# A change to a kernel

A Trainium2 kernel in raw Bass. Each change is traced through the code before it is run; then its result is given, and at the end why.

## The kernel

This version passes the check below.

~~~python
from contextlib import ExitStack
import numpy as np
import concourse.bass as bass
from concourse import mybir
F32 = mybir.dt.float32
F32R = mybir.dt.float32r
ALU = mybir.AluOpType
ACT = mybir.ActivationFunctionType
P = 128
NF = 27
BATCH, DENSE, H1, H2 = 2048, 16, 512, 256
NC = BATCH // P
NPAIR = NF * (NF - 1) // 2
SHIFTS = NPAIR // NF
FIRST_SHIFTS = -(-P // NF)
TAIL = NPAIR + DENSE + 1
KT = -(-TAIL // P)
KLAST = TAIL - (KT - 1) * P
NK = NF + KT
NT = NK + H2 * (H1 // P) // H1
GROUP = 4
NG = -(-NF // GROUP)
FP = 32
Q = P // FP
QUADS = P // (Q * Q)
SLOTS = 9
DW = NF + SHIFTS
AHEAD = 6
FETCHED = NF - 1
FETCH_FROM = 1
FETCH_BUFFERS = 2
FETCHES = NC // 2 - FETCH_FROM
IDS_AT_ONCE = 16
LAST_BUFFER = (FETCHES - 1) % FETCH_BUFFERS
LAST_FILL = {2: 18, 3: 19, 5: 20, 6: 21}
LAST_GROUPS = {1: 1, 3: 2, 6: 3}
STAGE = 4
def features(g):
    return range(g * GROUP, min((g + 1) * GROUP, NF))
def mlp_tower(nc, t, out):
    ids = t["ids"].rearrange("(c p) f -> c p f", p=P)
    dense = t["dense_ctx"].rearrange("(c t j) d -> c j t d", t=FP, j=Q)
    with ExitStack() as ctx:
        def sb(name, shape, dt=F32):
            return ctx.enter_context(nc.sbuf_tensor(name, shape, dt))
        def psum(name, shape):
            return ctx.enter_context(nc.psum_tensor(name, shape, F32))
        def sem(name):
            return ctx.enter_context(nc.semaphore(name))
        w1h = sb("w1_high", [P, NK, H1], F32R)
        w1l = sb("w1_low", [P, NK, H1], F32R)
        xs = [sb(f"x_split{i}", [P, 2, P, FP], F32R) for i in range(2)]
        rows = sb("rows", [P, SLOTS, P])
        AW = NF * FP
        arena = sb("arena", [P, AW + DW * DW])
        w_stage = arena[:, 0:STAGE * H1].rearrange("p (s n) -> p s n", s=STAGE)
        d_feat = arena[:, 0:NF * FP].rearrange("p (g t) -> p g t", t=FP)
        d_samp = arena[:, AW:AW + DW * DW].rearrange("p (g f) -> p g f", f=DW)
        below = bass.AP(d_samp.tensor, d_samp.offset + DW, [list(d_samp.ap[0]), [DW, SHIFTS], [DW + 1, NF]])
        above = bass.AP(d_samp.tensor, d_samp.offset + 1, [list(d_samp.ap[0]), [1, SHIFTS], [DW + 1, NF]])
        h1 = arena[:, AW:AW + H1]
        packed = sb("packed", [P, KT * P])
        th = sb("turned_high", [P, H1 // P, P], F32R)
        tl = sb("turned_low", [P, H1 // P, P], F32R)
        w2h = sb("w2_high", [P, H1 // P, H2], F32R)
        w2l = sb("w2_low", [P, H1 // P, H2], F32R)
        b2 = sb("b2", [P, H2])
        w3 = sb("w3", [P, H2])
        ident = sb("ident", [P, P])
        fetched = sb("fetched_rows", [P, FETCH_BUFFERS, P])
        fetch_ids = sb("fetch_ids", [FETCHES, P], t["ids"].dtype)
        idx = [sb(f"idx{i}", [P, NF], t["ids"].dtype) for i in range(2)]
        y = sb("y", [P, NC])
        yt = arena[0:NC, AW:AW + P]
        acc0_xt = psum("acc0_x_turned", [P, 2, H1])
        acc = [acc0_xt[:, 0, :], psum("acc1", [P, H1])]
        xt = acc0_xt[:, 1, :].rearrange("p (f b) -> p f b", b=P)
        gram = [psum(f"gram{i}", [P, Q, 2, P]) for i in range(2)]
        w_whole = [gram[s // 2][:, s % 2 * (Q // 2):(s % 2 + 1) * (Q // 2), :, :].rearrange("p i h b -> p (i h b)")
                   for s in range(STAGE)]
        last_gram = gram + [acc0_xt[:, :, :].rearrange("p a (i u b) -> p (a i) u b", u=2, b=P)]
        misc = psum("misc", [P, H1])
        spare = gram[0][:, 0:2, :, :].rearrange("p i u b -> p (i u) b")
        misc_turn = misc[:, :].rearrange("p (k b) -> p k b", b=P)
        gathered = [sem(f"gathered{s}") for s in range(SLOTS)]
        idx_in = [sem(f"idx_in{i}") for i in range(2)]
        w_in = [sem(f"w_in{s}") for s in range(STAGE)]
        w_high, w_low = sem("w_high"), sem("w_low")
        whole_act, whole_dve = sem("whole_act"), sem("whole_dve")
        ident_in, consts_in, cleared = sem("ident_in"), sem("consts_in"), sem("cleared")
        pack_first, pair_first, pair_first_high = sem("pack_first"), sem("pair_first"), sem("pair_first_high")
        relu_first, h1_first, h1_first_high = sem("relu_first"), sem("h1_first"), sem("h1_first_high")
        fetch_ids_in, fetched_done = sem("fetch_ids_in"), sem("fetched_done")
        fetched_rows = [sem(f"fetched_rows{n}") for n in range(FETCHES)]
        dense_in, slots_freed = sem("dense_in"), sem("slots_freed")
        x_turned, x_high, x_low = sem("x_turned"), sem("x_high"), sem("x_low")
        gram_done, gram_read = sem("gram_done"), sem("gram_read")
        gram_half = sem("gram_half")
        d_turned, widened, below_read, pack_done = sem("d_turned"), sem("widened"), sem("below_read"), sem("pack_done")
        pair_turned, pair_high, pair_low = sem("pair_turned"), sem("pair_high"), sem("pair_low")
        acc_done, h1_done = sem("acc_done"), sem("h1_done")
        h1_turned, h1t_high, h1t_low = sem("h1_turned"), sem("h1t_high"), sem("h1t_low")
        fc2_done, h2_done, y_done = sem("fc2_done"), sem("h2_done"), sem("y_done")
        y_turned, y_copied, stored = sem("y_turned"), sem("y_copied"), sem("stored")
        CONSTS = 2 * 16
        def tile_rows(k):
            return KLAST if k == NK - 1 else P
        def weights_before(g):
            return range((g - 1) * GROUP + AHEAD if g else 0, min(g * GROUP + AHEAD, NT))
        def whole_by_dve(k):
            return k % STAGE == STAGE - 1
        def wait_whole(engine, k):
            if whole_by_dve(k):
                engine.wait_ge(whole_dve, k // STAGE + 1)
            else:
                engine.wait_ge(whole_act, k - k // STAGE + 1)
        def split_tile(k):
            n = tile_rows(k)
            if k < NK:
                return w1h[0:n, k, :], w1l[0:n, k, :]
            ks = slice((k - NK) * (H1 // H2), (k - NK + 1) * (H1 // H2))
            return [w[:, ks, :].rearrange("p k n -> p (k n)") for w in (w2h, w2l)]
        def slot_of(par, f):
            n = par * NF + f
            return n % SLOTS, n // SLOTS
        USES = 2 * NF // SLOTS
        block = ctx.enter_context(nc.Block())
        @block.sync
        def _(sp):
            def fetch(n):
                if n >= FETCH_BUFFERS:
                    earlier = 2 * (n - FETCH_BUFFERS + FETCH_FROM) + 1
                    sp.wait_ge(x_turned, (earlier + 1) * NF)
                for r in range(0, P, IDS_AT_ONCE):
                    _, rows_of = nc.values_load_multi_w_load_instructions(
                        fetch_ids[n:n + 1, r:r + IDS_AT_ONCE], engines=[mybir.EngineType.SP],
                        min_val=0, max_val=t[f"tbl_{FETCHED}"].shape[0] - 1,
                        skip_runtime_bounds_check_because="ids are row numbers of their tables")
                    for i, row in enumerate(rows_of):
                        sp.dma_start(fetched[r + i:r + i + 1, n % FETCH_BUFFERS, :],
                                     t[f"tbl_{FETCHED}"][bass.ds(row, 1), :]).then_inc(fetched_rows[n], 16)
                sp.wait_ge(fetched_rows[n], 16 * P)
                sp.sem_inc(fetched_done, 1)
            sp.dma_start(idx[0][:, :], ids[0]).then_inc(idx_in[0], 16)
            sp.dma_start(ident[:, :], t["ident"]).then_inc(ident_in, 16)
            sp.dma_start(idx[1][:, :], ids[1]).then_inc(idx_in[1], 16)
            w2_tiles = t["W_top2"].rearrange("(t k p) n -> t p k n", p=P, k=H1 // H2)
            for k in range(NT):
                n, stage, a = tile_rows(k), w_stage[:, k % STAGE], (k - NF) * P
                if k >= STAGE:
                    sp.wait_ge(w_high, k - STAGE + 1)
                    wait_whole(sp, k - STAGE)
                if k < NF:
                    sp.dma_start(stage, t["w1"][k * P:(k + 1) * P]).then_inc(w_in[k % STAGE], 16)
                elif k < NK:
                    sp.dma_start(stage[0:n], t["w1_tail"][a:a + n]).then_inc(w_in[k % STAGE], 16)
                else:
                    sp.dma_start(stage.rearrange("p (k n) -> p k n", n=H2), w2_tiles[k - NK]).then_inc(w_in[k % STAGE], 16)
            sp.dma_start(b2[:, :], t["b_top2"].to_broadcast([P, H2])).then_inc(consts_in, 16)
            sp.dma_start(w3[:, :], t["W_top3"].to_broadcast([P, H2])).then_inc(consts_in, 16)
            odd = t["ids"].rearrange("(m s p) f -> m s p f", s=2, p=P)
            sp.dma_start(fetch_ids[:, :], odd[FETCH_FROM:, 1, :, FETCHED],
                         allow_slow_non_contiguous=True).then_inc(fetch_ids_in, 16)
            sp.wait_ge(fetch_ids_in, 16)
            for n in range(FETCHES):
                fetch(n)
            sp.wait_ge(y_copied, 1)
            sp.dma_start(out.rearrange("(c p) o -> c (p o)", p=P), yt).then_inc(stored, 16)
            sp.wait_ge(stored, 16)
        @block.gpsimd
        def _(pool):
            def gathers(m, par, first=False, but=()):
                pool.wait_ge(idx_in[par], 16 * (m + 1))
                for f in range(NF):
                    slot, _ = slot_of(par, f)
                    n = par * NF + f - SLOTS
                    if n >= 0 or not first:
                        pool.wait_ge(x_turned, m * (2 * NF) + n + 1)
                    if not first:
                        pool.sem_inc(slots_freed, 1)
                    if f in but:
                        continue
                    nc.gpsimd.indirect_dma_start(
                        rows[:, slot, :], None, t[f"tbl_{f}"],
                        bass.IndirectOffsetOnAxis(ap=idx[par][:, f:f + 1], axis=0),
                    ).then_inc(gathered[slot], 16)
            for par in range(2):
                gathers(0, par, first=True)
            with pool.Fori(FETCH_FROM, NC // 2) as m:
                gathers(m, 0)
                gathers(m, 1, but=(FETCHED,))
        @block.tensor
        def _(pe):
            def turn(m, par, f, buffer=None):
                slot, use = slot_of(par, f)
                source = rows[:, slot, :]
                if buffer is not None and par == 1 and f == FETCHED:
                    pe.wait_ge(fetched_done, m - FETCH_FROM + 1)
                    source = fetched[:, buffer, :]
                elif buffer is not None and slot == slot_of(1, FETCHED)[0]:
                    pe.wait_ge(gathered[slot], (m * (USES - 1) + FETCH_FROM + use + 1) * 16)
                else:
                    pe.wait_ge(gathered[slot], (m * USES + use + 1) * 16)
                if f % GROUP == 0 and not (isinstance(m, int) and m == 0 and par == 0 and f == 0):
                    pe.wait_ge(x_low, (m * 2 + par) * NG + f // GROUP)
                nc.tensor.transpose(xt[:, f % GROUP, :], source, ident[:, :]).then_inc(x_turned, 1)
            def turn_group(m, par, g, buffer=None):
                for f in features(g):
                    turn(m, par, f, buffer)
            def fc1(m, par, fs, first=False):
                for f in fs:
                    if f == 0 and not first:
                        pe.wait_ge(h1_done, m * 2 + par - 1)
                    if f % GROUP == 0:
                        pe.wait_ge(x_low, (m * 2 + par) * NG + f // GROUP + 1)
                    if first and par == 0:
                        pe.wait_ge(w_low, f + 1)
                    xh, xl = xs[par][:, 0, :, f], xs[par][:, 1, :, f]
                    nc.tensor.matmul(acc[par][:, :], xh, w1h[:, f, :], start=f == 0, stop=False)
                    nc.tensor.matmul(acc[par][:, :], xh, w1l[:, f, :], start=False, stop=False)
                    nc.tensor.matmul(acc[par][:, :], xl, w1h[:, f, :], start=False, stop=False)
            def grams(m, par, q, banks=gram):
                if isinstance(m, int) and m == 0 and par == 0 and q < 2:
                    pe.wait_ge(cleared, 1)
                    pe.wait_ge(w_low, NT)
                elif len(banks) == 2:
                    pe.wait_ge(gram_read, (m * 2 + par) * QUADS + q - 1)
                else:
                    pe.wait_ge(gram_read, (m * 2 + par) * QUADS + max(q - 2, 0))
                for i in range(Q):
                    s = (q * Q + i) * Q
                    mm = nc.tensor.matmul(banks[q % len(banks)][:, i, :, :], xs[par][:, 0, s:s + Q, :],
                                          xs[par][:, :, s:s + Q, :], start=True, stop=True)
                mm.then_inc(gram_done, 1)
            def turn_pairs(m, par, c):
                pe.wait_ge(pack_done, c + 1)
                pe.wait_ge(dense_in, (c + 1) * (Q * 16))
                if not (isinstance(c, int) and c == 0):
                    pe.wait_ge(y_done, c)
                for k in range(KT):
                    tr = nc.tensor.transpose(misc_turn[:, k, :], packed[:, k * P:(k + 1) * P], ident[:, :])
                tr.then_inc(pair_turned, 1)
            def fc1_pairs(m, par, c):
                pe.wait_ge(pair_high, c + 1)
                if isinstance(c, int) and c == 0:
                    pe.wait_ge(w_low, NK)
                size = [P] * (KT - 1) + [KLAST]
                for k, n in enumerate(size):
                    nc.tensor.matmul(acc[par][:, :], th[0:n, k, :], w1h[0:n, NF + k, :], start=False, stop=False)
                    nc.tensor.matmul(acc[par][:, :], th[0:n, k, :], w1l[0:n, NF + k, :], start=False, stop=False)
                pe.wait_ge(pair_low, c + 1)
                for k, n in enumerate(size):
                    mm = nc.tensor.matmul(acc[par][:, :], tl[0:n, k, :], w1h[0:n, NF + k, :],
                                          start=False, stop=k == KT - 1)
                mm.then_inc(acc_done, 1)
            def turn_h1(c):
                pe.wait_ge(h1_done, c + 1)
                for k in range(H1 // P):
                    tr = nc.tensor.transpose(misc_turn[:, k, :], h1[:, k * P:(k + 1) * P], ident[:, :])
                tr.then_inc(h1_turned, 1)
            def fc2(c, bank=misc):
                pe.wait_ge(h1t_high, c + 1)
                if bank is misc:
                    pe.wait_ge(h1t_low, c + 1)
                if isinstance(c, int) and c == 0:
                    pe.wait_ge(w_low, NT)
                for k in range(H1 // P):
                    nc.tensor.matmul(bank[:, 0:H2], th[:, k, :], w2h[:, k, :], start=k == 0, stop=False)
                    nc.tensor.matmul(bank[:, 0:H2], th[:, k, :], w2l[:, k, :], start=False, stop=False)
                if bank is not misc:
                    pe.wait_ge(h1t_low, c + 1)
                for k in range(H1 // P):
                    mm = nc.tensor.matmul(bank[:, 0:H2], tl[:, k, :], w2h[:, k, :], start=False, stop=k == H1 // P - 1)
                mm.then_inc(fc2_done, 1)
            def last_pairs(m, par, c):
                pe.wait_ge(pack_first, 1)
                nc.tensor.transpose(xt[:, 0, :], packed[:, 0:P], ident[:, :]).then_inc(pair_first, 1)
                pe.wait_ge(pack_done, c + 1)
                pe.wait_ge(dense_in, (c + 1) * (Q * 16))
                for k in range(1, KT):
                    tr = nc.tensor.transpose(spare[:, k, :], packed[:, k * P:(k + 1) * P], ident[:, :])
                tr.then_inc(pair_turned, 1)
                fc1(m, par, [NF - 1])
                size = [P] * (KT - 1) + [KLAST]
                for k, n in enumerate(size):
                    if k == 0:
                        pe.wait_ge(pair_first_high, 1)
                    elif k == 1:
                        pe.wait_ge(pair_high, c + 1)
                    nc.tensor.matmul(acc[par][:, :], th[0:n, k, :], w1h[0:n, NF + k, :], start=False, stop=False)
                    nc.tensor.matmul(acc[par][:, :], th[0:n, k, :], w1l[0:n, NF + k, :], start=False, stop=False)
                pe.wait_ge(pair_low, c + 1)
                for k, n in enumerate(size):
                    mm = nc.tensor.matmul(acc[par][:, :], tl[0:n, k, :], w1h[0:n, NF + k, :],
                                          start=False, stop=k == KT - 1)
                mm.then_inc(acc_done, 1)
            def last_fc2(c, bank):
                half = H1 // P // 2
                bank = bank[:, 0:H2]
                pe.wait_ge(h1_done, c)
                nc.tensor.matmul(bank, ident[:, :], b2[:, :], start=True, stop=False)
                pe.wait_ge(relu_first, 1)
                for k in range(half):
                    tr = nc.tensor.transpose(xt[:, k, :], h1[:, k * P:(k + 1) * P], ident[:, :])
                tr.then_inc(h1_first, 1)
                pe.wait_ge(h1_done, c + 1)
                for k in range(half, 2 * half):
                    tr = nc.tensor.transpose(spare[:, k, :], h1[:, k * P:(k + 1) * P], ident[:, :])
                tr.then_inc(h1_turned, 1)
                for k in range(2 * half):
                    if k == 0:
                        pe.wait_ge(h1_first_high, 1)
                    elif k == half:
                        pe.wait_ge(h1t_high, c + 1)
                    nc.tensor.matmul(bank, th[:, k, :], w2h[:, k, :], start=False, stop=False)
                    nc.tensor.matmul(bank, th[:, k, :], w2l[:, k, :], start=False, stop=False)
                pe.wait_ge(h1t_low, c + 1)
                for k in range(2 * half):
                    mm = nc.tensor.matmul(bank, tl[:, k, :], w2h[:, k, :], start=False, stop=k == 2 * half - 1)
                mm.then_inc(fc2_done, 1)
            def before(m, par):
                return (m, 0) if par else (m - 1, 1)
            def chunk(m, par, first=False, buffer=None):
                c = 2 * m + par
                pm, pp = before(m, par)
                for g in range(NG):
                    fs = features(g)
                    if g == 0 and not first:
                        turn_h1(c - 2)
                    if g < QUADS // 2:
                        grams(pm, pp, 2 * g)
                    ahead = (m, par, g + 1) if g + 1 < NG else (m, 1, 0) if par == 0 else (m + 1, 0, 0)
                    part = len(fs) - 2
                    if g >= QUADS // 2:
                        fc1(m, par, fs[:1], first)
                        turn_group(*ahead, buffer)
                        fc1(m, par, fs[1:part], first)
                    else:
                        fc1(m, par, fs[:part], first)
                    if g == 6:
                        fc1_pairs(pm, pp, c - 1)
                    if g < QUADS // 2:
                        turn_group(*ahead, buffer)
                    if g < QUADS // 2:
                        grams(pm, pp, 2 * g + 1)
                    if g == 1 and not first:
                        fc2(c - 2)
                    fc1(m, par, fs[part:], first)
                    if g == 5:
                        turn_pairs(pm, pp, c - 1)
            def first_chunk():
                turn_group(0, 0, 0)
                for g in range(NG):
                    fs, ahead = list(features(g)), list(features(g + 1)) if g + 1 < NG else []
                    for f in ahead[:2]:
                        turn(0, 0, f)
                    fc1(0, 0, fs[:1], first=True)
                    for f in ahead[2:]:
                        turn(0, 0, f)
                    fc1(0, 0, fs[1:], first=True)
                turn_group(0, 1, 0)
            def last_chunk():
                m, c = NC // 2 - 1, NC - 1
                turn_h1(c - 2)
                for q in range(QUADS):
                    grams(m, 0, q)
                    fc1(m, 1, [q])
                    if q in LAST_GROUPS:
                        turn_group(m, 1, LAST_GROUPS[q], buffer=LAST_BUFFER)
                    if q == 2:
                        fc2(c - 2)
                fc1(m, 1, [8, 9])
                turn_group(m, 1, 4, buffer=LAST_BUFFER)
                fc1(m, 1, [10, 11, 12])
                turn_pairs(m, 0, c - 1)
                fc1(m, 1, [13, 14, 15])
                turn_group(m, 1, 5, buffer=LAST_BUFFER)
                fc1_pairs(m, 0, c - 1)
                turn_group(m, 1, 6, buffer=LAST_BUFFER)
                fc1(m, 1, [16])
                turn_h1(c - 1)
                fc1(m, 1, [17])
                pe.wait_ge(x_low, NC * NG)
                for q in range(QUADS):
                    grams(m, 1, q, last_gram)
                    if q == 1:
                        fc2(c - 1)
                    if q in LAST_FILL:
                        fc1(m, 1, [LAST_FILL[q]])
                fc1(m, 1, [22, 23, 24, 25])
                last_pairs(m, 1, c)
                last_fc2(c, acc[0])
            pe.wait_ge(ident_in, 16)
            first_chunk()
            chunk(0, 1, first=True)
            with pe.Fori(0, (FETCHES - 1) // FETCH_BUFFERS) as k:
                for buffer in range(FETCH_BUFFERS):
                    for par in range(2):
                        chunk(k * FETCH_BUFFERS + (FETCH_FROM + buffer), par, buffer=buffer)
            chunk(NC // 2 - 1, 0, buffer=LAST_BUFFER)
            last_chunk()
            pe.wait_ge(y_done, NC)
            nc.tensor.transpose(misc[0:NC, 0:P], y[:, :], ident[:, :]).then_inc(y_turned, 1)
        @block.scalar
        def _(act):
            def load_ids(par, c):
                act.wait_ge(x_turned, (c - 1) * NF)
                act.dma_start(idx[par][:, :], ids[c]).then_inc(idx_in[par], 16)
            def load_dense(c):
                for j in range(Q):
                    act.dma_start(packed[FP * j:FP * j + FP, NPAIR:NPAIR + DENSE],
                                  dense[c, j]).then_inc(dense_in, 16)
            def high(m, par, g):
                n = len(features(g))
                a = g * GROUP
                act.wait_ge(x_turned, (m * 2 + par) * NF + a + n)
                nc.scalar.copy(xs[par][:, 0, :, a:a + n], xt[:, 0:n, :].rearrange("p f s -> p s f")).then_inc(x_high, 1)
            def w_split(k):
                n = tile_rows(k)
                act.wait_ge(w_in[k % STAGE], 16 * (k // STAGE + 1))
                if not whole_by_dve(k):
                    if k >= STAGE:
                        act.wait_ge(w_low, k - STAGE + 1)
                    nc.scalar.copy(w_whole[k % STAGE][0:n], w_stage[0:n, k % STAGE, :]).then_inc(whole_act, 1)
                nc.scalar.copy(split_tile(k)[0], w_stage[0:tile_rows(k), k % STAGE, :]).then_inc(w_high, 1)
            def half_high(c, q, banks=gram):
                act.wait_ge(gram_done, c * QUADS + q + 1)
                if q == 0:
                    if isinstance(c, int) and c == 0:
                        act.wait_ge(w_low, NT)
                    else:
                        act.wait_ge(d_turned, 2 * c)
                for j in range(Q):
                    a = FP * j
                    d = d_feat[a:a + FP, :, q * Q:(q + 1) * Q]
                    nc.scalar.mul(d, banks[q % len(banks)][a:a + FP, :, 0, a:a + NF].rearrange("p t g -> p g t"), 0.5).then_inc(gram_half, 1)
            def widen(c, last=False):
                act.wait_ge(d_turned, 2 * c + 1)
                nc.scalar.copy(d_samp[:, 0:NF, NF:DW], d_samp[:, 0:NF, 0:SHIFTS]).then_inc(widened, 1)
                if not last:
                    act.wait_ge(d_turned, 2 * (c + 1))
                    if not (isinstance(c, int) and c == 0):
                        act.wait_ge(y_done, c)
                    nc.scalar.copy(misc[:, 0:NPAIR].rearrange("p (k f) -> p k f", f=NF), below).then_inc(below_read, 1)
            def pairs_high(c):
                act.wait_ge(pair_turned, c + 1)
                nc.scalar.copy(th[:, 0:KT, :].rearrange("p k (t j) -> p k t j", j=Q),
                               misc_turn[:, 0:KT, :].rearrange("p k (j t) -> p k t j", j=Q)).then_inc(pair_high, 1)
            def relu1(par, c):
                act.wait_ge(acc_done, c + 1)
                nc.scalar.activation(h1, acc[par][:, :], ACT.Relu).then_inc(h1_done, 1)
            def h1_copy(c):
                act.wait_ge(h1_turned, c + 1)
                nc.scalar.copy(th[:, :, :], misc_turn).then_inc(h1t_high, 1)
            def last_pairs_high(c):
                act.wait_ge(pair_first, 1)
                one, rest = slice(0, 1), slice(1, KT)
                nc.scalar.copy(th[:, one, :].rearrange("p k (t j) -> p k t j", j=Q),
                               xt[:, one, :].rearrange("p k (j t) -> p k t j", j=Q)).then_inc(pair_first_high, 1)
                act.wait_ge(pair_turned, c + 1)
                nc.scalar.copy(th[:, rest, :].rearrange("p k (t j) -> p k t j", j=Q),
                               spare[:, rest, :].rearrange("p k (j t) -> p k t j", j=Q)).then_inc(pair_high, 1)
            def last_h1(par, c):
                half = H1 // 2
                act.wait_ge(acc_done, c + 1)
                nc.scalar.activation(h1[:, 0:half], acc[par][:, 0:half], ACT.Relu).then_inc(relu_first, 1)
                nc.scalar.activation(h1[:, half:H1], acc[par][:, half:H1], ACT.Relu).then_inc(h1_done, 1)
                half = H1 // P // 2
                act.wait_ge(h1_first, 1)
                nc.scalar.copy(th[:, 0:half, :], xt[:, 0:half, :]).then_inc(h1_first_high, 1)
                act.wait_ge(h1_turned, c + 1)
                nc.scalar.copy(th[:, half:2 * half, :], spare[:, half:2 * half, :]).then_inc(h1t_high, 1)
            def chunk(m, par, first=False, last=False):
                c = 2 * m + par
                for g in range(NG):
                    if g == 0 and not first:
                        h1_copy(c - 2)
                    if g < QUADS // 2:
                        half_high(c - 1, 2 * g)
                    high(*((m, par, g + 1) if g + 1 < NG else (m, 1, 0) if par == 0 else (m + 1, 0, 0)))
                    if g < QUADS // 2:
                        half_high(c - 1, 2 * g + 1)
                    if g == 4:
                        widen(c - 1)
                    if g == 5:
                        pairs_high(c - 1)
                        load_dense(c)
                        if not last:
                            load_ids(par, c + 2)
                    if g == 6:
                        relu1(1 - par, c - 1)
            def first_chunk():
                act.wait_ge(cleared, 1)
                load_dense(0)
                for g in range(NG + 1):
                    for k in weights_before(g):
                        w_split(k)
                    high(*((0, 0, g) if g < NG else (0, 1, 0)))
                load_ids(0, 2)
            def last_chunk():
                m, c = NC // 2 - 1, NC - 1
                h1_copy(c - 2)
                for q in range(QUADS):
                    half_high(c - 1, q)
                    if q in LAST_GROUPS:
                        high(m, 1, LAST_GROUPS[q])
                widen(c - 1)
                high(m, 1, 4)
                pairs_high(c - 1)
                load_dense(c)
                high(m, 1, 5)
                relu1(0, c - 1)
                high(m, 1, 6)
                h1_copy(c - 1)
                for q in range(QUADS):
                    half_high(c, q, last_gram)
                widen(c, last=True)
                last_pairs_high(c)
                last_h1(1, c)
            first_chunk()
            chunk(0, 1, first=True)
            with act.Fori(1, NC // 2 - 1) as m:
                for par in range(2):
                    chunk(m, par)
            chunk(NC // 2 - 1, 0, last=True)
            last_chunk()
        @block.vector
        def _(dve):
            def low(m, par, g):
                n = len(features(g))
                a = g * GROUP
                dve.wait_ge(x_high, (m * 2 + par) * NG + g + 1)
                nc.vector.tensor_tensor(xs[par][:, 1, :, a:a + n], xt[:, 0:n, :].rearrange("p f s -> p s f"),
                                        xs[par][:, 0, :, a:a + n].bitcast(F32),
                                        ALU.subtract).then_inc(x_low, 1)
            def w_split(k):
                n = tile_rows(k)
                if whole_by_dve(k):
                    dve.wait_ge(w_in[k % STAGE], 16 * (k // STAGE + 1))
                    if k >= STAGE:
                        dve.wait_ge(w_low, k - STAGE + 1)
                    nc.vector.tensor_copy(w_whole[k % STAGE][0:n], w_stage[0:n, k % STAGE, :]).then_inc(whole_dve, 1)
                wait_whole(dve, k)
                dve.wait_ge(w_high, k + 1)
                whole, (high, low_part) = w_whole[k % STAGE][0:n], split_tile(k)
                nc.vector.tensor_tensor(low_part, whole, high.bitcast(F32), ALU.subtract).then_inc(w_low, 1)
            def add_low(c, q, banks=gram):
                for j in range(Q):
                    a = FP * j
                    dve.wait_ge(gram_half, c * (QUADS * Q) + q * Q + j + 1)
                    d = d_feat[a:a + FP, :, q * Q:(q + 1) * Q]
                    ins = nc.vector.tensor_tensor(d, banks[q % len(banks)][a:a + FP, :, 1, a:a + NF].rearrange("p t g -> p g t"), d, ALU.add)
                ins.then_inc(gram_read, 1)
            def pack(c, last=False):
                dve.wait_ge(gram_read, (c + 1) * QUADS)
                if last:
                    dve.wait_ge(h1_turned, c)
                elif not (isinstance(c, int) and c == 0):
                    dve.wait_ge(h2_done, c)
                    dve.wait_ge(y_done, c)
                for a, n in ((0, NF), (NF, SHIFTS)):
                    nc.vector.transpose(d_samp[:, a:a + n, 0:FP], d_feat[:, 0:n, :]).then_inc(d_turned, 1)
                dve.wait_ge(d_turned, 2 * (c + 1))
                dve.wait_ge(widened, c + 1)
                if not (isinstance(c, int) and c == 0):
                    dve.wait_ge(pair_turned, c)
                pairs = packed[:, 0:NPAIR].rearrange("p (k f) -> p k f", f=NF)
                if last:
                    a, b = slice(0, FIRST_SHIFTS), slice(FIRST_SHIFTS, SHIFTS)
                    nc.vector.tensor_tensor(pairs[:, a, :], below[:, a, :], above[:, a, :], ALU.add).then_inc(pack_first, 1)
                    nc.vector.tensor_tensor(pairs[:, b, :], below[:, b, :], above[:, b, :], ALU.add).then_inc(pack_done, 1)
                    return
                dve.wait_ge(below_read, c + 1)
                copied = misc[:, 0:NPAIR].rearrange("p (k f) -> p k f", f=NF)
                nc.vector.tensor_tensor(pairs, copied, above, ALU.add).then_inc(pack_done, 1)
            def pairs_low(c):
                dve.wait_ge(pair_high, c + 1)
                nc.vector.tensor_tensor(tl[:, 0:KT, :].rearrange("p k (t j) -> p k t j", j=Q),
                                        misc_turn[:, 0:KT, :].rearrange("p k (j t) -> p k t j", j=Q),
                                        th[:, 0:KT, :].rearrange("p k (t j) -> p k t j", j=Q).bitcast(F32),
                                        ALU.subtract).then_inc(pair_low, 1)
            def h1_low(c):
                dve.wait_ge(h1t_high, c + 1)
                nc.vector.tensor_tensor(tl[:, :, :], misc_turn, th[:, :, :].bitcast(F32), ALU.subtract).then_inc(h1t_low, 1)
            def result(c, bank=misc):
                dve.wait_ge(fc2_done, c + 1)
                if isinstance(c, int) and c == 0:
                    dve.wait_ge(consts_in, CONSTS)
                h2 = bank[:, H2:2 * H2]
                nc.vector.tensor_tensor(h2, bank[:, 0:H2], b2[:, :], ALU.add).then_inc(h2_done, 1)
                dve.wait_ge(h2_done, c + 1)
                col = y[:, c:c + 1] if isinstance(c, int) else y[:, bass.ds(c, 1)]
                nc.vector.scalar_tensor_tensor(h2, h2, 0.0, w3[:, :], ALU.max, ALU.mult, accum_out=col).then_inc(y_done, 1)
            def last_pairs_low(c):
                for part, bank in ((slice(0, 1), xt), (slice(1, KT), spare)):
                    if part.start == 0:
                        dve.wait_ge(pair_first_high, 1)
                    else:
                        dve.wait_ge(pair_high, c + 1)
                    low_part = nc.vector.tensor_tensor(tl[:, part, :].rearrange("p k (t j) -> p k t j", j=Q),
                                                       bank[:, part, :].rearrange("p k (j t) -> p k t j", j=Q),
                                                       th[:, part, :].rearrange("p k (t j) -> p k t j", j=Q).bitcast(F32),
                                                       ALU.subtract)
                low_part.then_inc(pair_low, 1)
            def last_h1_low(c):
                half = H1 // P // 2
                for part, bank in ((slice(0, half), xt), (slice(half, 2 * half), spare)):
                    if part.start == 0:
                        dve.wait_ge(h1_first_high, 1)
                    else:
                        dve.wait_ge(h1t_high, c + 1)
                    low_part = nc.vector.tensor_tensor(tl[:, part, :], bank[:, part, :],
                                                       th[:, part, :].bitcast(F32), ALU.subtract)
                low_part.then_inc(h1t_low, 1)
            def last_result(c, bank):
                dve.wait_ge(fc2_done, c + 1)
                nc.vector.scalar_tensor_tensor(bank[:, H2:2 * H2], bank[:, 0:H2], 0.0, w3[:, :], ALU.max, ALU.mult,
                                               accum_out=y[:, c:c + 1]).then_inc(y_done, 1)
            def chunk(m, par, first=False):
                c = 2 * m + par
                for g in range(NG):
                    if g == 0 and not first:
                        h1_low(c - 2)
                    if g < QUADS // 2:
                        add_low(c - 1, 2 * g)
                    low(*((m, par, g + 1) if g + 1 < NG else (m, 1, 0) if par == 0 else (m + 1, 0, 0)))
                    if g < QUADS // 2:
                        add_low(c - 1, 2 * g + 1)
                    if g == 1 and not first:
                        result(c - 2)
                    if g == 4:
                        pack(c - 1)
                    if g == 5:
                        pairs_low(c - 1)
            def first_chunk():
                for g in range(NG + 1):
                    for k in weights_before(g):
                        w_split(k)
                    low(*((0, 0, g) if g < NG else (0, 1, 0)))
            def last_chunk():
                m, c = NC // 2 - 1, NC - 1
                h1_low(c - 2)
                for q in range(QUADS):
                    add_low(c - 1, q)
                    if q in LAST_GROUPS:
                        low(m, 1, LAST_GROUPS[q])
                    if q == 2:
                        result(c - 2)
                pack(c - 1)
                low(m, 1, 4)
                pairs_low(c - 1)
                low(m, 1, 5)
                low(m, 1, 6)
                h1_low(c - 1)
                for q in range(QUADS):
                    add_low(c, q, last_gram)
                pack(c, last=True)
                last_pairs_low(c)
                result(c - 1)
                last_h1_low(c)
                last_result(c, acc[0])
            for x in xs:
                for part in range(2):
                    nc.vector.memset(x[:, part, :, NF:FP].bitcast(F32), 0.0)
            nc.vector.memset(packed[:, NPAIR + DENSE:TAIL], 1.0)
            nc.vector.memset(packed[:, TAIL:], 0.0).then_inc(cleared, 1)
            first_chunk()
            chunk(0, 1, first=True)
            dve.wait_ge(consts_in, CONSTS)
            with dve.Fori(1, NC // 2 - 1) as m:
                for par in range(2):
                    chunk(m, par)
            chunk(NC // 2 - 1, 0)
            last_chunk()
            dve.wait_ge(y_turned, 1)
            nc.vector.tensor_copy(yt, misc[0:NC, 0:P]).then_inc(y_copied, 1)
def kernel(**inputs):
    import numpy as _np
    import concourse.bacc as _bacc
    from concourse import mybir as _mybir
    from concourse.bass_utils import run_bass_kernel_spmd as _run
    nc = _bacc.Bacc("TRN2", target_bir_lowering=False, num_devices=1, dynamic_dma_scratch_size=6144)
    given = {k: _np.ascontiguousarray(v) for k, v in inputs.items()}
    w1 = given.pop("W_top1")
    b1 = given.pop("b_top1")
    at = {}
    for i, j in zip(*_np.triu_indices(NF, k=1)):
        at[int(i), int(j)] = len(at)
    order = [at[min(f, (f + k) % NF), max(f, (f + k) % NF)] for k in range(1, SHIFTS + 1) for f in range(NF)]
    pair_rows = w1[NF * P:NF * P + NPAIR][_np.array(order)]
    given["w1"] = w1[:NF * P]
    given["w1_tail"] = _np.concatenate([pair_rows, w1[NF * P + NPAIR:], b1[None, :]], axis=0)
    given["b_top2"] = given["b_top2"].reshape(1, H2)
    given["W_top3"] = given["W_top3"].reshape(1, H2)
    given["ident"] = _np.eye(P, dtype=_np.float32)
    arrays, tensors = {}, {}
    for name, a in given.items():
        a = _np.ascontiguousarray(a)
        arrays[f"in_{name}_dram"] = a
        tensors[name] = nc.dram_tensor(f"in_{name}_dram", a.shape, _mybir.dt.from_np(a.dtype), kind="ExternalInput").ap()
    out = nc.dram_tensor("out_0_dram", (BATCH, 1), F32, kind="ExternalOutput").ap()
    mlp_tower(nc, tensors, out)
    r = _run(nc, [arrays], core_ids=[0])
    return r.results[0]["out_0_dram"]
~~~

## The check

Each version is built for the chip and then run in the instruction-level simulator with its race detector on. The run must end, and the outputs must be finite and agree with the reference within bounds. A version can fail by a data race, a semaphore race, a deadlock, NaN or inf, wrong values, a read of memory that it has not written, or a refusal by the build. The simulator fills memory that was never written with NaN and refuses most reads of bytes that still belong to an earlier tile.

## Change 1, to the kernel above

~~~diff
--- before.py
+++ after.py
@@ -4,6 +4,7 @@
 from concourse import mybir
 F32 = mybir.dt.float32
 F32R = mybir.dt.float32r
+U8 = mybir.dt.uint8
 ALU = mybir.AluOpType
 ACT = mybir.ActivationFunctionType
 P = 128
@@ -27,11 +28,11 @@
 DW = NF + SHIFTS
 AHEAD = 6
 FETCHED = NF - 1
-FETCH_FROM = 1
-FETCH_BUFFERS = 2
-FETCHES = NC // 2 - FETCH_FROM
-IDS_AT_ONCE = 16
-LAST_BUFFER = (FETCHES - 1) % FETCH_BUFFERS
+FETCH_CHUNKS = (3, 4, 6, 7, 9, 10, 12, 14, 15)
+FETCH_BUFFERS = 3
+FETCHES = len(FETCH_CHUNKS)
+IDS_AT_ONCE = 32
+ROW_BYTES = 4 * P
 LAST_FILL = {2: 18, 3: 19, 5: 20, 6: 21}
 LAST_GROUPS = {1: 1, 3: 2, 6: 3}
 STAGE = 4
@@ -90,7 +91,7 @@
         ident_in, consts_in, cleared = sem("ident_in"), sem("consts_in"), sem("cleared")
         pack_first, pair_first, pair_first_high = sem("pack_first"), sem("pair_first"), sem("pair_first_high")
         relu_first, h1_first, h1_first_high = sem("relu_first"), sem("h1_first"), sem("h1_first_high")
-        fetch_ids_in, fetched_done = sem("fetch_ids_in"), sem("fetched_done")
+        fetch_ids_in, offsets_done = sem("fetch_ids_in"), sem("offsets_done")
         fetched_rows = [sem(f"fetched_rows{n}") for n in range(FETCHES)]
         dense_in, slots_freed = sem("dense_in"), sem("slots_freed")
         x_turned, x_high, x_low = sem("x_turned"), sem("x_high"), sem("x_low")
@@ -123,27 +124,32 @@
         def slot_of(par, f):
             n = par * NF + f
             return n % SLOTS, n // SLOTS
+        def by_sp(c, f):
+            return f == FETCHED and c in FETCH_CHUNKS
+        def gathers_of_slot(slot, c, f):
+            return sum(n % SLOTS == slot and not by_sp(n // NF, n % NF) for n in range(c * NF + f + 1))
         USES = 2 * NF // SLOTS
         block = ctx.enter_context(nc.Block())
         @block.sync
         def _(sp):
             def fetch(n):
                 if n >= FETCH_BUFFERS:
-                    earlier = 2 * (n - FETCH_BUFFERS + FETCH_FROM) + 1
-                    sp.wait_ge(x_turned, (earlier + 1) * NF)
+                    sp.wait_ge(x_turned, (FETCH_CHUNKS[n - FETCH_BUFFERS] + 1) * NF)
+                table = t[f"tbl_{FETCHED}"].rearrange("v d -> (v d)").bitcast(U8)
                 for r in range(0, P, IDS_AT_ONCE):
-                    _, rows_of = nc.values_load_multi_w_load_instructions(
+                    _, offsets = nc.values_load_multi_w_load_instructions(
                         fetch_ids[n:n + 1, r:r + IDS_AT_ONCE], engines=[mybir.EngineType.SP],
-                        min_val=0, max_val=t[f"tbl_{FETCHED}"].shape[0] - 1,
+                        min_val=0, max_val=(t[f"tbl_{FETCHED}"].shape[0] - 1) * ROW_BYTES,
                         skip_runtime_bounds_check_because="ids are row numbers of their tables")
-                    for i, row in enumerate(rows_of):
-                        sp.dma_start(fetched[r + i:r + i + 1, n % FETCH_BUFFERS, :],
-                                     t[f"tbl_{FETCHED}"][bass.ds(row, 1), :]).then_inc(fetched_rows[n], 16)
-                sp.wait_ge(fetched_rows[n], 16 * P)
-                sp.sem_inc(fetched_done, 1)
+                    for i, offset in enumerate(offsets):
+                        sp.dma_start(fetched[r + i:r + i + 1, n % FETCH_BUFFERS, :].bitcast(U8),
+                                     table[bass.ds(offset, ROW_BYTES)].rearrange("(o b) -> o b", o=1)).then_inc(fetched_rows[n], 16)
             sp.dma_start(idx[0][:, :], ids[0]).then_inc(idx_in[0], 16)
             sp.dma_start(ident[:, :], t["ident"]).then_inc(ident_in, 16)
             sp.dma_start(idx[1][:, :], ids[1]).then_inc(idx_in[1], 16)
+            for n, c in enumerate(FETCH_CHUNKS):
+                sp.dma_start(fetch_ids[n:n + 1, :], ids[c, :, FETCHED].rearrange("(o p) -> o p", o=1),
+                             allow_slow_non_contiguous=True).then_inc(fetch_ids_in, 16)
             w2_tiles = t["W_top2"].rearrange("(t k p) n -> t p k n", p=P, k=H1 // H2)
             for k in range(NT):
                 n, stage, a = tile_rows(k), w_stage[:, k % STAGE], (k - NF) * P
@@ -158,10 +164,7 @@
                     sp.dma_start(stage.rearrange("p (k n) -> p k n", n=H2), w2_tiles[k - NK]).then_inc(w_in[k % STAGE], 16)
             sp.dma_start(b2[:, :], t["b_top2"].to_broadcast([P, H2])).then_inc(consts_in, 16)
             sp.dma_start(w3[:, :], t["W_top3"].to_broadcast([P, H2])).then_inc(consts_in, 16)
-            odd = t["ids"].rearrange("(m s p) f -> m s p f", s=2, p=P)
-            sp.dma_start(fetch_ids[:, :], odd[FETCH_FROM:, 1, :, FETCHED],
-                         allow_slow_non_contiguous=True).then_inc(fetch_ids_in, 16)
-            sp.wait_ge(fetch_ids_in, 16)
+            sp.wait_ge(offsets_done, 1)
             for n in range(FETCHES):
                 fetch(n)
             sp.wait_ge(y_copied, 1)
@@ -186,27 +189,26 @@
                     ).then_inc(gathered[slot], 16)
             for par in range(2):
                 gathers(0, par, first=True)
-            with pool.Fori(FETCH_FROM, NC // 2) as m:
-                gathers(m, 0)
-                gathers(m, 1, but=(FETCHED,))
+            for c in range(2, NC):
+                gathers(c // 2, c % 2, but=(FETCHED,) if c in FETCH_CHUNKS else ())
         @block.tensor
         def _(pe):
-            def turn(m, par, f, buffer=None):
-                slot, use = slot_of(par, f)
-                source = rows[:, slot, :]
-                if buffer is not None and par == 1 and f == FETCHED:
-                    pe.wait_ge(fetched_done, m - FETCH_FROM + 1)
-                    source = fetched[:, buffer, :]
-                elif buffer is not None and slot == slot_of(1, FETCHED)[0]:
-                    pe.wait_ge(gathered[slot], (m * (USES - 1) + FETCH_FROM + use + 1) * 16)
+            def turn(m, par, f):
+                c = 2 * m + par
+                if by_sp(c, f):
+                    n = FETCH_CHUNKS.index(c)
+                    pe.wait_ge(fetched_rows[n], 16 * P)
+                    source = fetched[:, n % FETCH_BUFFERS, :]
                 else:
-                    pe.wait_ge(gathered[slot], (m * USES + use + 1) * 16)
+                    slot, _ = slot_of(par, f)
+                    pe.wait_ge(gathered[slot], 16 * gathers_of_slot(slot, c, f))
+                    source = rows[:, slot, :]
                 if f % GROUP == 0 and not (isinstance(m, int) and m == 0 and par == 0 and f == 0):
                     pe.wait_ge(x_low, (m * 2 + par) * NG + f // GROUP)
                 nc.tensor.transpose(xt[:, f % GROUP, :], source, ident[:, :]).then_inc(x_turned, 1)
-            def turn_group(m, par, g, buffer=None):
+            def turn_group(m, par, g):
                 for f in features(g):
-                    turn(m, par, f, buffer)
+                    turn(m, par, f)
             def fc1(m, par, fs, first=False):
                 for f in fs:
                     if f == 0 and not first:
@@ -320,7 +322,7 @@
                 mm.then_inc(fc2_done, 1)
             def before(m, par):
                 return (m, 0) if par else (m - 1, 1)
-            def chunk(m, par, first=False, buffer=None):
+            def chunk(m, par, first=False):
                 c = 2 * m + par
                 pm, pp = before(m, par)
                 for g in range(NG):
@@ -333,14 +335,14 @@
                     part = len(fs) - 2
                     if g >= QUADS // 2:
                         fc1(m, par, fs[:1], first)
-                        turn_group(*ahead, buffer)
+                        turn_group(*ahead)
                         fc1(m, par, fs[1:part], first)
                     else:
                         fc1(m, par, fs[:part], first)
                     if g == 6:
                         fc1_pairs(pm, pp, c - 1)
                     if g < QUADS // 2:
-                        turn_group(*ahead, buffer)
+                        turn_group(*ahead)
                     if g < QUADS // 2:
                         grams(pm, pp, 2 * g + 1)
                     if g == 1 and not first:
@@ -366,17 +368,17 @@
                     grams(m, 0, q)
                     fc1(m, 1, [q])
                     if q in LAST_GROUPS:
-                        turn_group(m, 1, LAST_GROUPS[q], buffer=LAST_BUFFER)
+                        turn_group(m, 1, LAST_GROUPS[q])
                     if q == 2:
                         fc2(c - 2)
                 fc1(m, 1, [8, 9])
-                turn_group(m, 1, 4, buffer=LAST_BUFFER)
+                turn_group(m, 1, 4)
                 fc1(m, 1, [10, 11, 12])
                 turn_pairs(m, 0, c - 1)
                 fc1(m, 1, [13, 14, 15])
-                turn_group(m, 1, 5, buffer=LAST_BUFFER)
+                turn_group(m, 1, 5)
                 fc1_pairs(m, 0, c - 1)
-                turn_group(m, 1, 6, buffer=LAST_BUFFER)
+                turn_group(m, 1, 6)
                 fc1(m, 1, [16])
                 turn_h1(c - 1)
                 fc1(m, 1, [17])
@@ -393,11 +395,8 @@
             pe.wait_ge(ident_in, 16)
             first_chunk()
             chunk(0, 1, first=True)
-            with pe.Fori(0, (FETCHES - 1) // FETCH_BUFFERS) as k:
-                for buffer in range(FETCH_BUFFERS):
-                    for par in range(2):
-                        chunk(k * FETCH_BUFFERS + (FETCH_FROM + buffer), par, buffer=buffer)
-            chunk(NC // 2 - 1, 0, buffer=LAST_BUFFER)
+            for c in range(2, NC - 1):
+                chunk(c // 2, c % 2)
             last_chunk()
             pe.wait_ge(y_done, NC)
             nc.tensor.transpose(misc[0:NC, 0:P], y[:, :], ident[:, :]).then_inc(y_turned, 1)
@@ -636,6 +635,9 @@
                 for g in range(NG + 1):
                     for k in weights_before(g):
                         w_split(k)
+                    if g == 1:
+                        dve.wait_ge(fetch_ids_in, 16 * FETCHES)
+                        nc.vector.tensor_scalar(fetch_ids[:, :], fetch_ids[:, :], ROW_BYTES, None, ALU.mult).then_inc(offsets_done, 1)
                     low(*((0, 0, g) if g < NG else (0, 1, 0)))
             def last_chunk():
                 m, c = NC // 2 - 1, NC - 1
~~~

### Trace

1. The diff, hunk by hunk.
 - Constants: adds `U8`; `FETCH_CHUNKS` has 9 chunks; `FETCH_BUFFERS` goes 2 to 3, `IDS_AT_ONCE` 16 to 32; `ROW_BYTES` is 512.
 - Semaphores: `fetched_done` goes, `offsets_done` comes, `fetched_rows` has 9 members instead of 7.
 - Helpers `by_sp` and `gathers_of_slot` give the `gathered` counts.
 - `fetch(n)`: new `x_turned` target, byte view of the table, no wait at its end.
 - `fetch_ids`: nine one-row loads near the start of SP's stream.
 - SP waits on `offsets_done` before fetching.
 - Pool: `Fori` becomes Python loop c = 2..15, `but` by chunk.
 - PE: `turn` uses the new waits and sources; `buffer` arguments go; `Fori` becomes c = 2..14.
 - DVE: one `tensor_scalar` over `fetch_ids` in `first_chunk`.

2. SBUF space, in bytes per partition. TAIL = 351+16+1 = 368, KT = 3, NK = 30. `w1h`+`w1l` = 122880, `xs` = 65536, `rows` = 4608, `arena` = (864+1600)*4 = 9856, `packed` = 1536, `th`+`tl` = 4096, `w2h`+`w2l` = 8192, `b2`+`w3` = 2048, `ident` = 512, `fetched` = 1536, `fetch_ids` = 512, `idx` = 216 and `y` = 64 at 4-byte ids. The sum is 221592. With `dynamic_dma_scratch_size=6144` it is 227736 against 229376 (224 KiB active per partition, as the Trainium skill's SBUF page states). 1640 bytes remain, where 2152 remained before. Rounding the small tensors costs under 200 bytes. It fits unless a hidden reserve lies between the two remainders, which no printed line shows.

3. The ids. Are the bytes of `fetch_ids` complete before DVE reads them? SP issues nine DMAs, n = 0..8, each filling `fetch_ids[n:n+1, :]` from `ids[c, :, FETCHED]`, 128 elements, each adding 16 to `fetch_ids_in`. DVE waits `16 * FETCHES` = 144, the sum of all nine, so no partial mix can meet it. All 9 rows are written, and the operand `fetch_ids[:, :]` is exactly 9 rows. SP reads them only after `sp.wait_ge(offsets_done, 1)`, attached to the DVE instruction itself. This closes.

4. Arithmetic of `tensor_scalar(..., ROW_BYTES, None, ALU.mult)`. The vector engine computes in fp32, and the Trainium skill's VectorE page gives integers as exact only below 2^24. Do the products pass that bound wrongly? For id 100000 the product is 51,200,000, above 2^24. But 512 is a power of two, so the product keeps the significand of the id; with ids below 2^24 the product is exact in fp32, and within the int32 range it converts back exactly. The int32 range would need over 4 million rows to be exceeded, and the table shape is not printed. The operand is SBUF to SBUF, one source, starting at partition 0. Its neighbours, `w_split` and `low`, touch other bytes.

5. Byte addressing. `table` is the flat table as U8, and `bass.ds(offset, ROW_BYTES)` selects 512 bytes at id*512. The destination `fetched[r + i:r + i + 1, n % FETCH_BUFFERS, :].bitcast(U8)` is [1, 512], equal in shape and dtype, so there is no cast on an HWDGE queue. Largest offset (V-1)*512 plus 512 equals the table's size, in bounds. r runs 0, 32, 64, 96, so all 128 partitions are filled. Thirty-two values are live at once instead of 16, but each is now used as the address offset without a row multiply. The register capacity of SP is not given by the Trainium skill; this stays an open build risk.

6. Can a wait on `fetched_rows[n]` pass too early now that PE reads it directly? 128 DMAs each add 16, and `pe.wait_ge(fetched_rows[n], 16 * P)` asks for 2048, the whole total. The semaphore belongs to one n alone, so another fetch cannot fill the count. The partial-count warning for shared DMA semaphores does not apply to a full total.

7. Buffer reuse with three buffers. Fetches 0, 1, 2 (chunks 3, 4, 6) take buffers 0, 1, 2 with no wait. Fetch 3 (chunk 7, buffer 0) waits `x_turned` >= (3+1)*27 = 108, which includes the transpose of chunk 3's feature 26, the reader of buffer 0. That transpose followed PE's wait for 2048 on `fetched_rows[0]`, so the earlier writes are ordered too. Fetch 5 (chunk 10, buffer 2) waits for 7*27 = 189. Fetch 8 (chunk 15, buffer 2) waits for (10+1)*27 = 297, after fetch 5's use. PE picks `n % FETCH_BUFFERS` with the same n. Removing SP's own completion wait loses no order.

8. Counts in `gathered`. 54 is a multiple of 9, so the global n has the same slot as `slot_of`. Feature 26 is n = 26 or 53 in a pair, slot 8 both times. For c = 1, f = 26 the count is 6, all from the first two chunks. Middle trip c = 4, f = 8, global n = 116: residues 8 from 8 to 116 number 13, minus n = 107 (chunk 3, feature 26), giving 12. Pool has issued 6 in pair 0, 5 in pair 1 and this one: 12. For c = 14, f = 26 and c = 15, f = 26 no gather is issued and PE takes the `fetched` branch. For c = 15, f = 17, n = 422, 47 residues minus the eight earlier SP fetches, chunks 3 through 14, give 39; Pool skipped the same eight. Agreement throughout.

9. Slot reuse after a skipped gather. After chunk 4 skips slot 8 at n = 26, the next user is par 1, f = 8: Pool waits m*54+26+1, the turn of the fetched feature itself, later than the slot's last real reader. After chunk 3 the next user at m = 2, f = 8 waits 108. Only one gather per slot is in flight, so no increment can meet another use's wait.

10. Index tables. ACT's `load_ids(par, c)` waits (c-1)*NF turns, meaning chunk c-2 is fully turned. Every real gather using that `idx` was waited for by PE, and a skipped feature reads no `idx`. Pool's wait is still 16*(m+1). Pair 1 needs 32 on each `idx_in`; the initial load and the first reload supply it.

11. PE unrolled. c = 2..14, then `last_chunk` at 15, matches ACT and DVE: 2..13 in `Fori`, 14, then 15. With int values, `fc2(0)` at c = 2 now adds a wait on `w_low` for NT, already met. `grams(0, 1, q)` does not take the par 0 branch; `turn_pairs` gets c-1 >= 1. Lookahead for c = 3 is (2, 0, 0), correct.

12. Deadlock. The nine id loads precede every SP wait, so DVE's wait at g = 1 is fed. SP's weight loop needs `w_high` and whole copies, which do not need `offsets_done`. DVE then advances and SP fetches; chunk 3 needs only fetch 0. Fetch 7 waits 10*27 = 270, needing chunk 9, which fetch 4 serves. No cycle forms. The last `x_turned` value is 432.

13. Weighing. No fault is found in data, counts or cycles. The riskiest new access is SP overwriting a `fetched` buffer without its former completion wait; `sp.wait_ge(x_turned, (FETCH_CHUNKS[n - FETCH_BUFFERS] + 1) * NF)` together with PE's full wait closes it. Remaining risks are build matters: 32 live SP values and 1640 spare bytes. The forecast is a pass.

Verdict before the run: it passes the check (chance of passing: 82 in 100).

### Result

The version passed the check.

## Why change 1 passed

A near version produced NaN or inf:

~~~text
NonfiniteError: acc0_x_turned has 59 nan elements, 0.12003580729166667%
~~~

From that version to this one (the hunks that bear on the fault; 9 others are left out):

~~~diff
--- before.py
+++ after.py
@@ -93,5 +92,5 @@
         pack_first, pair_first, pair_first_high = sem("pack_first"), sem("pair_first"), sem("pair_first_high")
         relu_first, h1_first, h1_first_high = sem("relu_first"), sem("h1_first"), sem("h1_first_high")
-        fetch_ids_in, fetched_done = sem("fetch_ids_in"), sem("fetched_done")
+        fetch_ids_in, offsets_done = sem("fetch_ids_in"), sem("offsets_done")
         fetched_rows = [sem(f"fetched_rows{n}") for n in range(FETCHES)]
         dense_in, slots_freed = sem("dense_in"), sem("slots_freed")
@@ -143,9 +145,10 @@
                         sp.dma_start(fetched[r + i:r + i + 1, n % FETCH_BUFFERS, :].bitcast(U8),
                                      table[bass.ds(offset, ROW_BYTES)].rearrange("(o b) -> o b", o=1)).then_inc(fetched_rows[n], 16)
-                sp.wait_ge(fetched_rows[n], 16 * P)
-                sp.sem_inc(fetched_done, 1)
             sp.dma_start(idx[0][:, :], ids[0]).then_inc(idx_in[0], 16)
             sp.dma_start(ident[:, :], t["ident"]).then_inc(ident_in, 16)
             sp.dma_start(idx[1][:, :], ids[1]).then_inc(idx_in[1], 16)
+            for n, c in enumerate(FETCH_CHUNKS):
+                sp.dma_start(fetch_ids[n:n + 1, :], ids[c, :, FETCHED].rearrange("(o p) -> o p", o=1),
+                             allow_slow_non_contiguous=True).then_inc(fetch_ids_in, 16)
             w2_tiles = t["W_top2"].rearrange("(t k p) n -> t p k n", p=P, k=H1 // H2)
             for k in range(NT):
@@ -162,8 +165,5 @@
             sp.dma_start(b2[:, :], t["b_top2"].to_broadcast([P, H2])).then_inc(consts_in, 16)
             sp.dma_start(w3[:, :], t["W_top3"].to_broadcast([P, H2])).then_inc(consts_in, 16)
-            odd = t["ids"].rearrange("(m s p) f -> m s p f", s=2, p=P)
-            sp.dma_start(fetch_ids[:, :], odd[FETCH_FROM:, 1, :, FETCHED],
-                         allow_slow_non_contiguous=True).then_inc(fetch_ids_in, 16)
-            sp.wait_ge(fetch_ids_in, 16)
+            sp.wait_ge(offsets_done, 1)
             for n in range(FETCHES):
                 fetch(n)
@@ -640,4 +636,7 @@
                     for k in weights_before(g):
                         w_split(k)
+                    if g == 1:
+                        dve.wait_ge(fetch_ids_in, 16 * FETCHES)
+                        nc.vector.tensor_scalar(fetch_ids[:, :], fetch_ids[:, :], ROW_BYTES, None, ALU.mult).then_inc(offsets_done, 1)
                     low(*((0, 0, g) if g < NG else (0, 1, 0)))
             def last_chunk():
~~~

The easiest place to break is the unit of the fetch address. `table` is a U8 view and `table[bass.ds(offset, ROW_BYTES)]` starts at a byte, but the loads fill `fetch_ids` with row numbers. What keeps it right is `nc.vector.tensor_scalar(fetch_ids[:, :], fetch_ids[:, :], ROW_BYTES, None, ALU.mult)`, run after `dve.wait_ge(fetch_ids_in, 16 * FETCHES)` and before SP passes `sp.wait_ge(offsets_done, 1)`.

The near version already has the byte view and `bass.ds(offset, ROW_BYTES)`, but no multiply. A row number then serves as a byte offset. An id that is no multiple of 4 joins bytes of two floats, and some such patterns are NaN. The message fits: 59 elements at 0.12003580729166667% means 49152 examined, which is 128 partitions times 3*128 columns. That is likely ScalarE's `high` reading `xt[:, 0:n, :]` for group 6, features 24 to 26, the group that holds `FETCHED`. The message does not name the instruction.

The rule, that offset and view must use one unit, comes from the code. Exactness comes from the Trainium skill's VectorE page (fp32 compute): a factor of 512 is a power of two, so ids below 2^24 keep their value in fp32. Behaviour on a chip: not run.

The trace in hindsight. The forecast was right. Steps 3 to 5 decided it: complete ids, exact scaling, then a 512-byte slice at id*512. The final ranking put buffer reuse first, while the near run shows that the scaling is the sharper risk; steps 4 and 5 had closed it. The recount agrees: 221592 bytes and 1640 left, counts 6, 12 and 39, waits 108, 189, 270 and 297. The pass settles the two build doubts, space and 32 values loaded at once. Step 4 rested in part on the unprinted table height; the run shows only that these inputs fit.

To carry over. When a dynamic row index becomes an offset into a byte view, check that every loaded index is multiplied by the row's bytes, exactly, and that the address reader waits for that multiply.
